# A change to a kernel

A Trainium2 kernel in raw Bass. Each change is traced through the code before it is run; then its result is given, and at the end why.

## The inputs

From the reference program:

~~~python
kernel_name = 'mk_conv_preact_d4_conv_nchw512_r2_dc5b54'
~~~

The reference program's inputs, by name, type and shape:

~~~text
x: float32 [32, 256, 28, 28]
L0_conv_gate_w: float32 [8, 256]
L0_conv_gate_b: float32 [8]
L0_conv_expert_w: float32 [8, 256, 256]
L1_conv_dw_w: float32 [256, 1, 3, 3]
L1_conv_dw_b: float32 [256]
L1_conv_bn1_g: float32 [256]
L1_conv_bn1_b: float32 [256]
L1_conv_bn1_m: float32 [256]
L1_conv_bn1_v: float32 [256]
L1_conv_pw_w: float32 [256, 256, 1, 1]
L1_conv_pw_b: float32 [256]
L1_conv_bn2_g: float32 [256]
L1_conv_bn2_b: float32 [256]
L1_conv_bn2_m: float32 [256]
L1_conv_bn2_v: float32 [256]
L2_conv_Wqkv: float32 [256, 768]
L2_conv_bqkv: float32 [768]
L2_conv_Wln: float32 [256, 256]
L2_conv_bln: float32 [256]
~~~

## The kernel

This version passes the check below. Parts that the changes do not touch are left out, as marked.

~~~python
from contextlib import ExitStack
import concourse.bass as bass
from concourse import mybir
ALU = mybir.AluOpType
ACT = mybir.ActivationFunctionType
F32 = mybir.dt.float32
F32R = mybir.dt.float32r
BF16 = mybir.dt.bfloat16
AX = mybir.AxisListType
P = 128
IMAGES = 32
C = 256
J = C // P
H = W = 28
HW = H * W
HALF = HW // 2
EXPERTS = 8
GROUP = C // 32
TAPS = 9
PH, PW = H + 2, W + 2
TOK = 112
M = HW // TOK
BOX_STEPS = 4
STRIPS = 4
SUB = P // STRIPS
PACKED = EXPERTS // STRIPS
GATE_STEPS = 17
XW = HW + 2
UNROLL = 2
STAGES = 7
PARAMS = ["dw_b", "pw_b", "b_ln", "b_v", "bn1_g", "bn1_b", "bn1_m", "bn1_v", "bn2_g", "bn2_b", "bn2_m", "bn2_v"]
GN_EPS = 1e-5
BN_EPS = 1e-5
DW_BELOW = 3.999999761581421
PW_BELOW = 0.0009999999310821295
DIV_EPS = 1e-7
NORM_EPS = 1e-12
GN_SQ, GN_VAR, GN_R, GN_DONE = 1, 2, 3, 4
class Image:
    def __init__(self, pair, offset):
        self.pair, self.offset = pair, offset
    def __sub__(self, n):
        return Image(self.pair, self.offset - n)
    def __add__(self, n):
        return Image(self.pair, self.offset + n)
    def times(self, per, more=0):
        if self.pair is None:
            return per * self.offset + more
        return self.pair * (per * UNROLL) + (per * self.offset + more)
    @property
    def odd(self):
        return self.offset % 2
    @property
    def active(self):
        return self.pair is not None or 0 <= self.offset < IMAGES
    @property
    def first(self):
        return self.pair is None and self.offset == 0
    @property
    def started(self):
        return self.pair is not None or self.offset >= 0
class Count:
    def __init__(self, sem, per=1):
        self.sem, self.per = sem, per
    def at(self, image, count=None):
        return image.times(self.per, self.per if count is None else count)
class DmaCount:
    def __init__(self, sems):
        self.sems = sems
    def of(self, image):
        return self.sems[image.odd]
    def at(self, image):
        turn = 16 * (image.offset // 2 + 1)
        return turn if image.pair is None else image.pair * 16 + turn
def build(nc, x, gate_wT, gate_b, expert_rows, mix_pattern, dw_w, channel_params, pw_wT, w_qk, b_qk, w_vT, w_ln, group_mean, ident, out):
    with ExitStack() as ctx:
        def sb(name, shape, dt=F32):
            return ctx.enter_context(nc.sbuf_tensor(name, shape, dt))
        def sem(name):
            return ctx.enter_context(nc.semaphore(name))
        def sig(name, per=1):
            return Count(sem(name), per)
# ... lines 83 to 92 left out
        w_out = sb("w_out", [P, 2, J, C], F32R)
        gmean = sb("gmean", [P, P])
        idn = sb("idn", [P, P])
        ones = sb("ones", [P, P])
# ... lines 97 to 105 left out
        bv_ln = sb("bv_ln", [P, C])
# ... lines 107 to 121 left out
        kx_parts = sb("kx_parts", [P, 2, J, C], F32R)
        attn_parts = sb("attn_parts", [P, 2, J, C], F32R)
# ... lines 124 to 156 left out
        qk_eps = sb("qk_eps", [TOK, 2, M])
        qk_rec = sb("qk_rec", [TOK, 2, M])
        k_rec2 = sb("k_rec2", [TOK, M])
        q_nsq = sb("q_nsq", [TOK, M])
        q_norm = sb("q_norm", [TOK, M])
        q_alpha = sb("q_alpha", [TOK, 3, M])
        k_norm = sb("k_norm", [P, J])
        k_inv = sb("k_inv", [P, 2, J])
        k_rows = sb("k_rows", [P, 2, C])
        conv_ps = ctx.enter_context(nc.psum_tensor("conv_ps", [P, 4, 512], F32))
        tile_ps = ctx.enter_context(nc.psum_tensor("tile_ps", [P, 3, 512], F32))
        small_ps = ctx.enter_context(nc.psum_tensor("small_ps", [P, 512], F32))
        held = {name: sem(f"held_{name}") for name in ("dve", "pool", "sp")}
        def hold(eng, name):
            eng.sem_inc(held[name], 1)
        gate_loaded = sem("gate_loaded")
        w_loaded = sem("w_loaded")
        experts_loaded = sem("experts_loaded")
        setup_dve = sem("setup_dve")
# ... lines 176 to 215 left out
        k4_ready = sig("k4_ready")
        xT_mm = sig("xT_mm", 4)
        xT_ready = sig("xT_ready", M)
        kx_mm = sig("kx_mm")
        kx_hi = sig("kx_hi")
        kx_lo = sig("kx_lo")
        ksum_mm = sig("ksum_mm")
        ksum_read = sig("ksum_read")
        knorm_mm = sig("knorm_mm")
        knorm_read = sig("knorm_read")
        kinv_step = sig("kinv_step", 2)
        attn_w_mm = sig("attn_w_mm")
        attn_hi = sig("attn_hi", J)
        attn_lo = sig("attn_lo", J)
        qT_mm = sig("qT_mm", 4)
        qT_hi = sig("qT_hi", 4)
        qT_lo = sig("qT_lo", 4)
        value_mm = sig("value_mm", J)
        attn_mm = sig("attn_mm", J)
        x3_ready = sig("x3_ready", J)
        x3pad_ready = sig("x3pad_ready", J)
        box_step = [sig(f"box_step{j}", BOX_STEPS) for j in range(J)]
        x4_ready = sig("x4_ready", J)
        x_dram = x.rearrange("b (j p) h w -> b p j (h w)", p=P)
        out_dram = out.rearrange("b (j p) h w -> b p j (h w)", p=P)
        def half(j):
            return slice(j * P, (j + 1) * P)
        def split(tile):
            return tile.rearrange("p (a n) -> p a n", a=2)
        def box_operands(j, n):
            inner = x3pad[:, j, 1:1 + H, 1:1 + W]
            sums = row_sums[:, j, 1:1 + H, :]
            return [(sums, x3pad[:, j, 1:1 + H, 0:W], inner),
                    (sums, sums, x3pad[:, j, 1:1 + H, 2:2 + W]),
                    (inner, row_sums[:, j, 0:H, :], sums),
                    (inner, inner, row_sums[:, j, 2:2 + H, :])][n]
        def conv_banks(j):
            return conv_ps[:, 2 * j:2 * j + 2, 0:HALF]
        def run(eng, step):
            first, last = 8, IMAGES - 2
            for t in range(-1, first):
                step(Image(None, t))
            with eng.Fori(first // UNROLL, last // UNROLL) as pair:
                for u in range(UNROLL):
                    step(Image(pair, u))
            for t in range(last, IMAGES + STAGES - 2):
                step(Image(None, t))
        PAIRS = [[2 * b, 2 * b + 1] if 2 * b + 1 < M else [2 * b] for b in range(4)]
        QUADS = [(j, ms) for j in range(J) for ms in ([0, 1, 2, 3], [4, 5, 6])]
        TAP_TURNS = [(j, n) for n in range(TAPS) for j in range(J)]
# ... lines 266 to 282 left out
        GATE_LOADED, LOADED, EXPERTS_LOADED = 16 * len(gate_loads), 16 * len(loads), 16 * PACKED * STRIPS
        @block.sync
        def _(sp):
            sp.dma_start(x0[:, 0, :, 0:HW], x_dram[0]).then_inc(x_loaded.sems[0], 16)
            for dst, src in gate_loads:
                sp.dma_start(dst, src).then_inc(gate_loaded, 16)
            for dst, src in loads:
                sp.dma_start(dst, src).then_inc(w_loaded, 16)
            for g in range(PACKED):
                for s in range(STRIPS):
                    sp.dma_start(expert_sb[:, g, s, :], expert_rows[:, g, s, :]).then_inc(experts_loaded, 16)
            def step(t):
                Z, F = t + 1, t - 5
                if Z.active and (Z.pair is not None or Z.offset > 0):
                    if (Z - 2).active:
                        sp.wait_ge(x1_ready.sem, x1_ready.at(Z - 2))
                        hold(sp, "sp")
                    sp.dma_start(x0[:, Z.odd, :, 0:HW], x_dram[Z.times(1)]).then_inc(x_loaded.of(Z), 16)
                if F.active:
                    sp.wait_ge(x4_ready.sem, x4_ready.at(F))
                    sp.dma_start(out_dram[F.times(1)], x3[:, F.odd]).then_inc(stored.of(F), 16)
# ... lines 304 to 307 left out
        def _(pe):
            def setup():
                pe.wait_ge(w_loaded, LOADED)
                for i in range(J):
                    for d in range(J):
                        mm = nc.tensor.matmul(tile_ps[:, 0, i * C:(i + 1) * C], wvT_sb[:, d, half(i)],
                                              wln_sb[:, d, :], start=(d == 0), stop=(d == J - 1))
                mm.then_inc(setup_pe, 1)
                for o in range(J):
                    for d in range(J):
                        mm = nc.tensor.matmul(tile_ps[:, 1, o:o + 1], wln_sb[:, d, half(o)], bv_col[:, d:d + 1],
                                              start=(d == 0), stop=(d == J - 1))
                for d in range(J):
                    mm = nc.tensor.matmul(tile_ps[:, 2, 0:C], bv_col[:, d:d + 1].to_broadcast([P, P]), wln_sb[:, d, :],
                                          start=(d == 0), stop=(d == J - 1))
                mm.then_inc(setup_pe, 1)
            def setup_done():
                pe.wait_ge(setup_dve, SETUP_DVE)
                pe.wait_ge(bias_moved, 48)
            pe.wait_ge(gate_loaded, GATE_LOADED)
            pe.wait_ge(setup_pool, SETUP_POOL)
            def wait_free(*readers):
                for img, count, k in readers:
                    if img.active:
                        pe.wait_ge(count.sem, count.at(img, k))
                        return
            def group_means(Z, A, C_, E):
# ... lines 335 to 344 left out
                nc.tensor.matmul(small_ps[:, 0:16], gmean[:], gn_in[:].rearrange("p l n -> p (l n)"), start=True,
                                 stop=True).then_inc(gn_mm.sem, 1)
            def gate_logits(A):
                pe.wait_ge(gn_read.sem, gn_read.at(A))
                pe.wait_ge(gate_step.sem, gate_step.at(A, 3))
                for j in range(J):
                    mm = nc.tensor.matmul(small_ps[:, 0:EXPERTS], ones[:], gate_in[:, j, :], start=(j == 0),
                                          stop=(j == J - 1))
                mm.then_inc(gate_mm.sem, 1)
            def conv_tile(j, parts, first=True, last=True):
                for i, (wt, act) in enumerate(parts):
                    for a in range(2):
                        mm = nc.tensor.matmul(conv_ps[:, 2 * j + a, 0:HALF], wt[:, half(j)],
                                              act[:, a * HALF:(a + 1) * HALF],
                                              start=(first and i == 0), stop=(last and i == len(parts) - 1),
                                              skip_group_check=True)
                return mm
            def by_parts(wt, act):
                return [(wt[:, u, i, :], act[:, v, i, :]) for i in range(J) for u, v in ((0, 0), (0, 1), (1, 0))]
            def q_to_channels(E, banks):
                pe.wait_ge(qa_ready.sem, qa_ready.at(E))
                before = [[], [(E, knorm_read, 1)], [(E, qT_lo, 1)], [(E, qT_lo, 2)]]
                for n in banks:
                    j, ms = QUADS[n]
                    wait_free(*before[n])
                    for s, m in enumerate(ms):
                        mm = nc.tensor.transpose(tile_ps[:, QT_BANK[n], s * TOK:(s + 1) * TOK], q2[:, m, half(j)],
                                                 idn[0:TOK, 0:TOK])
                    mm.then_inc(qT_mm.sem, 1)
            def to_tokens(b, bank, source):
                for s, m in enumerate(PAIRS[b]):
                    for i in range(J):
                        mm = nc.tensor.transpose(tile_ps[0:TOK, bank, s * C + i * P:s * C + (i + 1) * P],
                                                 source[:, i, m * TOK:(m + 1) * TOK], idn[:])
                return mm
            def key_sums(D):
                pe.wait_ge(rec_step.sem, rec_step.at(D))
                pe.wait_ge(k4_ready.sem, k4_ready.at(D))
                pe.wait_ge(xT_ready.sem, xT_ready.at(D))
                for n in range(2 * M):
                    m, strip = n % M, n % STRIPS
                    weight, keys, cols = (qk_rec[:, 1, m:m + 1], k2, slice(0, C)) if n < M else (k_rec2[:, m:m + 1], k4, slice(C, 2 * C))
                    mm = nc.tensor.matmul(tile_ps[strip * SUB:(strip + 1) * SUB, KSUM_BANK, cols],
                                          weight.to_broadcast([TOK, SUB]), keys[:, m, :], start=(m < STRIPS),
                                          stop=(m + STRIPS >= M), skip_group_check=True)
                mm.then_inc(ksum_mm.sem, 1)
            def key_norms(E):
                pe.wait_ge(ksum_read.sem, ksum_read.at(E))
                for c in range(J):
                    mm = nc.tensor.matmul(tile_ps[:, KSUM_BANK, c:c + 1], k_rows[:, 1, half(c)], ones[:, 0:1], start=True,
                                          stop=True, skip_group_check=True)
                mm.then_inc(knorm_mm.sem, 1)
            def attention_weights(E):
                pe.wait_ge(kx_lo.sem, kx_lo.at(E))
                pe.wait_ge(ksum_read.sem, ksum_read.at(E))
                for c in range(J):
                    dst = tile_ps[:, ATTN_BANK, c * C:(c + 1) * C]
                    nc.tensor.matmul(dst, k_rows[:, 0, half(c)], bv_ln[:], start=True, stop=False)
                    for i in range(J):
                        for u, v in ((0, 0), (0, 1), (1, 0)):
                            mm = nc.tensor.matmul(dst, kx_parts[:, u, i, half(c)], w_out[:, v, i, :], start=False,
                                                  stop=(i == J - 1 and u == 1))
                mm.then_inc(attn_w_mm.sem, 1)
            def value_out(B, D, E, F, j):
                wait_free((B, x1_ready, j + 1), (D, y_ready, j + 1), (F, x3_ready, j + 1))
                conv_tile(j, by_parts(w_out, xn2_parts), last=False).then_inc(value_mm.sem, 1)
            def attention_out(E, j):
                pe.wait_ge(attn_lo.sem, attn_lo.at(E))
                pe.wait_ge(qT_lo.sem, qT_lo.at(E))
                conv_tile(j, by_parts(attn_parts, qT_parts), first=False).then_inc(attn_mm.sem, 1)
            def pointwise(C_, halves):
                pe.wait_ge(h_ready.sem, h_ready.at(C_))
                pe.wait_ge(pw_masked_ready.sem, pw_masked_ready.at(C_))
                for j in halves:
                    wait_free((C_ - 2, x3_ready, j + 1), (C_ + 1, x1_ready, j + 1))
                    conv_tile(j, [(pw_masked[:, i, :], h[:, C_.odd, i, :]) for i in range(J)]).then_inc(pw_mm.sem, 1)
            def queries_keys(D):
                pe.wait_ge(xn2_lo.sem, xn2_lo.at(D))
                before = [[(D - 1, qT_lo, 3)], [(D - 1, qT_lo, 4)], [(D - 1, attn_lo, J)]
                          ] + [[(D, k2_ready, m - 2)] for m in range(3, M)]
                for m in range(M):
                    wait_free(*before[m])
                    bank = tile_ps[0:TOK, QK_BANK[m], :]
                    nc.tensor.matmul(bank, ones16[:], bqk16[:], start=True, stop=False)
                    for i in range(J):
                        for u, v in ((0, 0), (0, 1), (1, 0)):
                            mm = nc.tensor.matmul(bank, xn2_parts[:, u, i, m * TOK:(m + 1) * TOK], wqk[:, v, i, :],
                                                  start=False, stop=(i == J - 1 and u == 1))
                    mm.then_inc(qk_mm.sem, 1)
            def x2_to_tokens(D, banks):
                pe.wait_ge(xn2_ready.sem, xn2_ready.at(D))
                before = [[(D, k2_ready, 5)], [(D, k2_ready, 6)], [(D, k2_ready, 7)], [(D, xT_ready, 2)]]
                for b in banks:
                    wait_free(*before[b])
                    to_tokens(b, XT_BANK[b], xn2).then_inc(xT_mm.sem, 1)
            def mix_experts(A):
                pe.wait_ge(experts_loaded, EXPERTS_LOADED)
                pe.wait_ge(gate_step.sem, gate_step.at(A))
                for g in range(PACKED):
                    for s in range(STRIPS):
                        mm = nc.tensor.matmul(small_ps[s * SUB:(s + 1) * SUB, :], mix_w[:, g, :], expert_sb[:, g, s, :],
                                              start=(g == 0), stop=(g == PACKED - 1), skip_group_check=True)
                mm.then_inc(mix_mm.sem, 1)
            def mixed_conv(A):
                pe.wait_ge(mean_column.sem, mean_column.at(A))
                pe.wait_ge(mixed_ready.sem, mixed_ready.at(A))
                for j in range(J):
                    wait_free((A - 2, y_ready, j + 1), (A - 1, x1_ready, j + 1))
                    for i in range(J):
                        for a in range(2):
                            more = a
                            mm = nc.tensor.matmul(conv_ps[:, 2 * j + a, 0:HALF + more],
                                                  mixed[:, i * C + j * P:i * C + (j + 1) * P],
                                                  x0[:, A.odd, i, a * HALF:(a + 1) * HALF + more],
                                                  start=(i == 0), stop=(i == J - 1), skip_group_check=True)
                    mm.then_inc(conv0_mm.sem, 1)
            def keys_x(D):
                pe.wait_ge(k2_ready.sem, k2_ready.at(D))
                pe.wait_ge(xT_ready.sem, xT_ready.at(D))
                for i in range(J):
                    for m in range(M):
                        mm = nc.tensor.matmul(tile_ps[:, KX_BANK, i * C:(i + 1) * C], xT[:, m, half(i)], k2[:, m, :],
                                              start=(m == 0), stop=(m == M - 1))
                mm.then_inc(kx_mm.sem, 1)
            def step(t):
                Z, A, B, C_, D, E, F = (t + 1 - n for n in range(STAGES))
# ... lines 471 to 507 left out
        def _(dve):
            setup = [0]
            def did(ins):
                ins.then_inc(setup_dve, 1)
                setup[0] += 1
                dve.wait_ge(setup_dve, setup[0])
            def parts_of(dst, source):
                did(nc.vector.tensor_copy(dst[:, 0], source))
                did(nc.vector.tensor_tensor(dst[:, 1], source, dst[:, 0].bitcast(F32), ALU.subtract))
# ... lines 517 to 552 left out
            def variances(A):
                dve.wait_ge(gn_mm.sem, gn_mm.at(A))
                nc.vector.tensor_copy(gn_avg[:].rearrange("p l n -> p (l n)"), small_ps[:, 0:16]
                                      ).then_inc(gn_read.sem, 1)
                dve.wait_ge(gn_read.sem, gn_read.at(A))
                mean, mean_sq = gn_avg[:, :, 0:2], gn_avg[:, :, 2:4]
                nc.vector.tensor_tensor(gn_sq[:], mean, mean, ALU.mult).then_inc(gn.sem, 1)
                dve.wait_ge(gn.sem, gn.at(A, GN_SQ))
                nc.vector.scalar_tensor_tensor(gn_var[:], mean_sq, GN_EPS, gn_sq[:], ALU.add,
                                               ALU.subtract).then_inc(gn.sem, 1)
            def scales_shifts(A):
                dve.wait_ge(gn_sqrt.sem, gn_sqrt.at(A))
                nc.vector.reciprocal(gn_r[:], gn_sd[:]).then_inc(gn.sem, 1)
                dve.wait_ge(gn.sem, gn.at(A, GN_R))
                nc.vector.scalar_tensor_tensor(gn_s[:], gn_avg[:, :, 0:2], -1.0, gn_r[:], ALU.mult,
                                               ALU.mult).then_inc(gn.sem, 1)
            def gate_logits(A):
                s = gate_step
                dve.wait_ge(gn.sem, gn.at(A))
                nc.vector.scalar_tensor_tensor(pooled[:, 0, :], gn_in[:, 0, 0:2], 1.0 / HW, gn_r[:, 0, :], ALU.mult,
                                               ALU.mult).then_inc(s.sem, 1)
                dve.wait_ge(s.sem, s.at(A, 1))
                nc.vector.tensor_tensor(pooled[:, 1, :], pooled[:, 0, :], gn_s[:, 0, :], ALU.add).then_inc(s.sem, 1)
                dve.wait_ge(s.sem, s.at(A, 2))
                nc.vector.tensor_tensor(gate_in[:], gate_w_sb[:],
                                        pooled[:, 1, :].unsqueeze(2).to_broadcast([P, J, EXPERTS]),
                                        ALU.mult).then_inc(s.sem, 1)
            def sparsemax(A):
# ... lines 581 to 593 left out
                dve.wait_ge(s.sem, s.at(A, 8))
                nc.vector.tensor_tensor(support[:, 1, :], support[:, 0, :], z[:], ALU.mult).then_inc(s.sem, 1)
                dve.wait_ge(s.sem, s.at(A, 9))
                nc.vector.tensor_reduce(tau[:, 0:2], support[:], AX.X, ALU.add).then_inc(s.sem, 1)
                dve.wait_ge(s.sem, s.at(A, 10))
                nc.vector.reciprocal(tau[:, 2:3], tau[:, 0:1]).then_inc(s.sem, 1)
                nc.vector.tensor_scalar(tau[:, 1:2], tau[:, 1:2], -1.0, None, ALU.add).then_inc(s.sem, 1)
                dve.wait_ge(s.sem, s.at(A, 12))
                nc.vector.tensor_tensor(tau[:, 3:4], tau[:, 1:2], tau[:, 2:3], ALU.mult).then_inc(s.sem, 1)
                dve.wait_ge(s.sem, s.at(A, 13))
                nc.vector.tensor_scalar(gate[:, 0, :], z[:], tau[:, 3:4], 0.0, ALU.subtract, ALU.max).then_inc(s.sem, 1)
                dve.wait_ge(s.sem, s.at(A, 14))
                nc.vector.tensor_tensor(gate[:, 1, :], gate[:, 0, :], mix_const[:, 0:EXPERTS], ALU.mult).then_inc(s.sem, 1)
                dve.wait_ge(s.sem, s.at(A, 15))
                nc.vector.tensor_reduce(gate_own[:], gate[:, 1, :].rearrange("p (g k) -> p g k", g=PACKED), AX.X,
                                        ALU.add).then_inc(s.sem, 1)
                dve.wait_ge(s.sem, s.at(A, 16))
                if (A - 1).active:
                    dve.wait_ge(mix_mm.sem, mix_mm.at(A - 1))
                nc.vector.tensor_tensor(mix_w[:], mix_const[:, EXPERTS:].unsqueeze(1).to_broadcast([P, PACKED, SUB]),
                                        gate_own[:].unsqueeze(2).to_broadcast([P, PACKED, SUB]),
                                        ALU.mult).then_inc(s.sem, 1)
            def depthwise(B, turns):
                for j, tap in TAP_TURNS[turns]:
                    if tap == 0:
                        dve.wait_ge(xpad_ready.sem, xpad_ready.at(B, j + 1))
                        if (B - 2).active:
                            dve.wait_ge(pw_mm.sem, pw_mm.at(B - 2))
                    acc = h[:, B.odd, j, :].rearrange("p (h w) -> p h w", w=W)
                    view = xpad[:, j, tap // 3:tap // 3 + H, tap % 3:tap % 3 + W]
                    scalar = dw_sb[:, j, tap:tap + 1]
                    if tap == 0:
                        dve.wait_ge(w_loaded, LOADED)
                        ins = nc.vector.tensor_scalar(acc, view, scalar, None, ALU.mult)
                    else:
                        dve.wait_ge(dw_step[j].sem, dw_step[j].at(B, tap))
                        ins = nc.vector.scalar_tensor_tensor(acc, view, scalar, acc, ALU.mult, ALU.add)
                    ins.then_inc(dw_step[j].sem, 1)
            def h_mask(C_):
                dve.wait_ge(h_over_sum.sem, h_over_sum.at(C_))
                if (C_ - 1).active:
                    dve.wait_ge(pw_masked_ready.sem, pw_masked_ready.at(C_ - 1))
                nc.vector.scalar_tensor_tensor(hmask[:], h_over[:], ones[:, 0:1], zeros[:], ALU.mult,
                                               ALU.is_gt).then_inc(hmask_step.sem, 1)
            def make_x2(C_):
                dve.wait_ge(y_ready.sem, y_ready.at(C_))
                dve.wait_ge(y_over_sum.sem, y_over_sum.at(C_))
                nc.vector.tensor_scalar(ymask[:], y_over[:], 0.0, None, ALU.is_gt).then_inc(ymask_step.sem, 1)
                dve.wait_ge(ymask_step.sem, ymask_step.at(C_))
                for j in range(J):
                    y = x2[:, C_.odd, j, :]
                    nc.vector.scalar_tensor_tensor(y, y, ymask[:, j:j + 1], x1[:, C_.odd, j, :], ALU.mult, ALU.add,
                                                   accum_out=gn_in[:, 2, j:j + 1]).then_inc(x2_ready.sem, 1)
            def make_x1(A):
                if (A - 2).active:
                    dve.wait_ge(x2_ready.sem, x2_ready.at(A - 2))
                for j in range(J):
                    dve.wait_ge(conv0_mm.sem, conv0_mm.at(A, j + 1))
                    shift = conv_ps[:, 2 * j + 1, HALF:HALF + 1]
                    nc.vector.scalar_tensor_tensor(split(x1[:, A.odd, j, :]), conv_banks(j), shift,
                                                   split(x0[:, A.odd, j, 0:HW]), ALU.subtract, ALU.add,
                                                   accum_out=gn_in[:, 1, j:j + 1]).then_inc(x1_ready.sem, 1)
            def make_x3(E):
                if (E - 2).active:
                    dve.wait_ge(stored.of(E - 2), stored.at(E - 2))
                for j in range(J):
                    dve.wait_ge(attn_mm.sem, attn_mm.at(E, j + 1))
                    nc.vector.scalar_tensor_tensor(split(x3[:, E.odd, j, :]), conv_banks(j), b_out[:, j:j + 1],
                                                   split(x2[:, E.odd, j, :]), ALU.add, ALU.add,
                                                   accum_out=gn_in[:, 3, j:j + 1]).then_inc(x3_ready.sem, 1)
            def box_sums(F, steps):
                for n in steps:
                    if n == 0:
                        dve.wait_ge(x3pad_ready.sem, x3pad_ready.at(F, 1))
                        dve.wait_ge(setup_pool, SETUP_POOL)
                    else:
                        dve.wait_ge(box_step[0].sem, box_step[0].at(F, n))
                    dst, a, b = box_operands(0, n)
                    nc.vector.scalar_tensor_tensor(dst, a, ones[:, 0:1], b, ALU.mult, ALU.add).then_inc(box_step[0].sem, 1)
            def make_x4(F):
                for j in range(J):
                    dve.wait_ge(box_step[j].sem, box_step[j].at(F))
                    x4 = x3[:, F.odd, j, :].rearrange("p (h w) -> p h w", w=W)
                    nc.vector.scalar_tensor_tensor(x4, x3pad[:, j, 1:1 + H, 1:1 + W], 1.0 / TAPS, x4, ALU.mult,
                                                   ALU.add).then_inc(x4_ready.sem, 1)
            def q_low(E, quads):
                for n in quads:
                    j, ms = QUADS[n]
                    cols = slice(ms[0] * TOK, (ms[-1] + 1) * TOK)
                    dve.wait_ge(qT_hi.sem, qT_hi.at(E, n + 1))
                    nc.vector.tensor_tensor(qT_parts[:, 1, j, cols], tile_ps[:, QT_BANK[n], 0:len(ms) * TOK],
                                            qT_parts[:, 0, j, cols].bitcast(F32), ALU.subtract).then_inc(qT_lo.sem, 1)
            def key_norms(E):
                dve.wait_ge(knorm_read.sem, knorm_read.at(E))
                nc.vector.tensor_scalar(k_inv[:, 0, :], k_norm[:], NORM_EPS, None, ALU.max).then_inc(kinv_step.sem, 1)
                dve.wait_ge(kinv_step.sem, kinv_step.at(E, 1))
                nc.vector.reciprocal(k_inv[:, 1, :], k_inv[:, 0, :]).then_inc(kinv_step.sem, 1)
            def attention_weights_low(E):
                dve.wait_ge(attn_hi.sem, attn_hi.at(E))
                for c in range(J):
                    nc.vector.scalar_tensor_tensor(attn_parts[:, 1, c, :], tile_ps[:, ATTN_BANK, c * C:(c + 1) * C],
                                                   k_inv[:, 1, c:c + 1], attn_parts[:, 0, c, :].bitcast(F32),
                                                   ALU.mult, ALU.subtract).then_inc(attn_lo.sem, 1)
            def x2_low(D):
                for j in range(J):
                    dve.wait_ge(xn2_hi.sem, xn2_hi.at(D, j + 1))
                    nc.vector.tensor_tensor(xn2_parts[:, 1, j, :], xn2[:, j, :], xn2_parts[:, 0, j, :].bitcast(F32),
                                            ALU.subtract).then_inc(xn2_lo.sem, 1)
            def reciprocal_sums(D):
                dve.wait_ge(k2_ready.sem, k2_ready.at(D))
                nc.vector.tensor_scalar(qk_eps[:], qk_sum[:], DIV_EPS, None, ALU.add).then_inc(rec_step.sem, 1)
                dve.wait_ge(rec_step.sem, rec_step.at(D, 1))
                if (D - 1).active:
                    dve.wait_ge(ksum_mm.sem, ksum_mm.at(D - 1))
                nc.vector.reciprocal(qk_rec[:], qk_eps[:]).then_inc(rec_step.sem, 1)
                dve.wait_ge(rec_step.sem, rec_step.at(D, 2))
                nc.vector.tensor_tensor(k_rec2[:], qk_rec[:, 1, :], qk_rec[:, 1, :], ALU.mult).then_inc(rec_step.sem, 1)
            def q_scales(D):
                dve.wait_ge(q_root.sem, q_root.at(D))
                nc.vector.tensor_scalar(q_alpha[:, 0, :], q_norm[:], NORM_EPS, None, ALU.max).then_inc(alpha_step.sem, 1)
                dve.wait_ge(alpha_step.sem, alpha_step.at(D, 1))
                nc.vector.reciprocal(q_alpha[:, 1, :], q_alpha[:, 0, :]).then_inc(alpha_step.sem, 1)
                dve.wait_ge(alpha_step.sem, alpha_step.at(D, 2))
                nc.vector.scalar_tensor_tensor(q_alpha[:, 2, :], q_alpha[:, 1, :], float(HW) ** -0.5, qk_rec[:, 0, :],
                                               ALU.mult, ALU.mult).then_inc(alpha_step.sem, 1)
            def kx_low(E):
                dve.wait_ge(kx_hi.sem, kx_hi.at(E))
                nc.vector.tensor_tensor(kx_parts[:, 1], tile_ps[:, KX_BANK, :].rearrange("p (i c) -> p i c", i=J),
                                        kx_parts[:, 0].bitcast(F32), ALU.subtract).then_inc(kx_lo.sem, 1)
            def step(t):
                Z, A, B, C_, D, E, F = (t + 1 - n for n in range(STAGES))
# ... lines 725 to 728 left out
                    kx_low(E)
                if A.active:
                    gate_logits(A)
                if E.active:
                    key_norms(E)
                    q_low(E, range(2))
                if B.active:
                    depthwise(B, slice(0, 1))
                if E.active:
                    attention_weights_low(E)
                    q_low(E, range(2, 4))
                if B.active:
                    depthwise(B, slice(1, 2))
                if A.active:
                    sparsemax(A)
                if t.first:
                    setup_weights()
                if D.active:
                    x2_low(D)
                if E.active:
# ... lines 749 to 777 left out
        def _(act):
            def setup():
                act.wait_ge(setup_dve, SETUP_BN)
                nc.scalar.activation(bn_shift[:], bn_tmp[:], ACT.Sqrt).then_inc(setup_act, 1)
                for k in range(3):
                    act.dma_start(bqk16[k:k + 1, :], bqk_parts[:, k, :]).then_inc(bias_moved, 16)
            act.wait_ge(setup_pool, SETUP_POOL)
            def junk_free(*writers):
                for img, count in writers:
                    if img.active:
                        act.wait_ge(count.sem, count.at(img))
                        return
            def deviations(A):
                act.wait_ge(gn.sem, gn.at(A, GN_VAR))
                nc.scalar.activation(gn_sd[:], gn_var[:], ACT.Sqrt).then_inc(gn_sqrt.sem, 1)
            def sum_squares(layer, img, source, ready):
                for j in range(J):
                    act.wait_ge(ready.sem, ready.at(img, j + 1))
                    nc.scalar.activation(junk[:, j * HW:(j + 1) * HW], source[:, j, :], ACT.Square,
                                         accum_out=gn_in[:, layer, 2 + j:3 + j]).then_inc(gn_sums[layer].sem, 1)
            def normalise(A, layer, outs, source, signal):
                act.wait_ge(gn.sem, gn.at(A))
                for j in range(J):
                    nc.scalar.activation(outs[j], source[j], ACT.Identity, bias=gn_s[:, layer, j:j + 1],
                                         scale=gn_r[:, layer, j:j + 1]).then_inc(signal.sem, 1)
            def normalise_x2(A, D):
                if (D - 1).active:
                    act.wait_ge(xT_mm.sem, xT_mm.at(D - 1))
                    act.wait_ge(xn2_lo.sem, xn2_lo.at(D - 1))
                normalise(A, 2, [xn2[:, j, :] for j in range(J)], [x2[:, D.odd, j, :] for j in range(J)], xn2_ready)
            def normalise_x3(A, F):
                if (F - 1).active:
                    act.wait_ge(x4_ready.sem, x4_ready.at(F - 1))
                normalise(A, 3, [x3pad[:, j, 1:1 + H, 1:1 + W] for j in range(J)],
                          [x3[:, F.odd, j, :].rearrange("p (h w) -> p h w", w=W) for j in range(J)], x3pad_ready)
            def mean_columns(A):
                act.wait_ge(gn_read.sem, gn_read.at(A))
                nc.scalar.copy(x0[:, A.odd, :, HW], gn_avg[:, 0, 0:2]).then_inc(mean_column.sem, 1)
            def scaled_mix(A):
                act.wait_ge(gn.sem, gn.at(A))
                act.wait_ge(mix_mm.sem, mix_mm.at(A))
                if (A - 1).active:
                    act.wait_ge(conv0_mm.sem, conv0_mm.at(A - 1))
                for i in range(J):
                    nc.scalar.activation(mixed[:, i * C:(i + 1) * C], small_ps[:, i * C:(i + 1) * C], ACT.Identity,
                                         scale=gn_r[:, 0, i:i + 1]).then_inc(mixed_ready.sem, 1)
            def x0_sum(Z, n):
                func, first = ((ACT.Square, 2), (ACT.Identity, 0))[n // J]
                j = n % J
                if n == 0:
                    act.wait_ge(x_loaded.of(Z), x_loaded.at(Z))
                    if (Z - 1).active:
                        act.wait_ge(gate_step.sem, gate_step.at(Z - 1, 1))
                if n >= J:
                    act.wait_ge(gn_sums[0].sem, gn_sums[0].at(Z, n - J + 1))
                nc.scalar.activation(junk[:, j * HW:(j + 1) * HW], x0[:, Z.odd, j, 0:HW], func,
                                     accum_out=gn_in[:, 0, first + j:first + j + 1]).then_inc(gn_sums[0].sem, 1)
            def q_high(E, quads):
                if (E - 1).active:
                    act.wait_ge(attn_mm.sem, attn_mm.at(E - 1))
                for n in quads:
                    j, ms = QUADS[n]
                    act.wait_ge(qT_mm.sem, qT_mm.at(E, n + 1))
                    nc.scalar.copy(qT_parts[:, 0, j, ms[0] * TOK:(ms[-1] + 1) * TOK],
                                   tile_ps[:, QT_BANK[n], 0:len(ms) * TOK]).then_inc(qT_hi.sem, 1)
            def copy_tokens(D, tiles):
                if (D - 1).active:
                    act.wait_ge(kx_mm.sem, kx_mm.at(D - 1))
                act.wait_ge(rec_step.sem, rec_step.at(D, 2))
                for m in tiles:
                    act.wait_ge(xT_mm.sem, xT_mm.at(D, m // 2 + 1))
                    nc.scalar.activation(xT[:, m, :], tile_ps[0:TOK, XT_BANK[m // 2], m % 2 * C:(m % 2 + 1) * C],
                                         ACT.Identity, scale=qk_rec[:, 1, m:m + 1]).then_inc(xT_ready.sem, 1)
            def key_rows(E):
                if (E - 1).active:
                    act.wait_ge(attn_w_mm.sem, attn_w_mm.at(E - 1))
                act.wait_ge(ksum_mm.sem, ksum_mm.at(E))
                nc.scalar.copy(k_rows[:], tile_ps[:, KSUM_BANK, :].rearrange("p (a c) -> p a c", a=2)).then_inc(ksum_read.sem, 1)
            def key_norms(E):
                act.wait_ge(knorm_mm.sem, knorm_mm.at(E))
                nc.scalar.activation(k_norm[:], tile_ps[:, KSUM_BANK, 0:J], ACT.Sqrt, scale=1.0 / SUB).then_inc(knorm_read.sem, 1)
            def fourth_powers(D):
                act.wait_ge(k2_ready.sem, k2_ready.at(D))
                nc.scalar.activation(k4[:], k2[:], ACT.Square).then_inc(k4_ready.sem, 1)
            def attention_weights_high(E):
                act.wait_ge(attn_w_mm.sem, attn_w_mm.at(E))
                act.wait_ge(kinv_step.sem, kinv_step.at(E))
                for c in range(J):
                    nc.scalar.activation(attn_parts[:, 0, c, :], tile_ps[:, ATTN_BANK, c * C:(c + 1) * C],
                                         ACT.Identity, scale=k_inv[:, 1, c:c + 1]).then_inc(attn_hi.sem, 1)
            def x2_high(D):
                act.wait_ge(xn2_ready.sem, xn2_ready.at(D))
                if (D - 1).active:
                    act.wait_ge(value_mm.sem, value_mm.at(D - 1))
                for j in range(J):
                    nc.scalar.copy(xn2_parts[:, 0, j, :], xn2[:, j, :]).then_inc(xn2_hi.sem, 1)
            def relu_h(B, j):
                act.wait_ge(dw_step[j].sem, dw_step[j].at(B))
                nc.scalar.activation(h[:, B.odd, j, :], h[:, B.odd, j, :], ACT.Relu, bias=bn_shift[:, 0, j:j + 1],
                                     scale=bn_scale[:, 0, j:j + 1]).then_inc(h_ready.sem, 1)
            def sum_over_h(B, j):
                if (B - 1).active:
                    act.wait_ge(hmask_step.sem, hmask_step.at(B - 1))
                    act.wait_ge(h_over_sum.sem, h_over_sum.at(B - 1, j + 1))
                act.wait_ge(h_ready.sem, h_ready.at(B, j + 1))
                nc.scalar.activation(over[:, 0, j, :], h[:, B.odd, j, :], ACT.Relu, bias=below[:, 0:1],
                                     accum_out=h_over[:, j:j + 1]).then_inc(h_over_sum.sem, 1)
            def sum_over_y(C_, j):
                if (C_ - 1).active:
                    act.wait_ge(ymask_step.sem, ymask_step.at(C_ - 1))
                    act.wait_ge(y_over_sum.sem, y_over_sum.at(C_ - 1, j + 1))
                act.wait_ge(y_ready.sem, y_ready.at(C_, j + 1))
                nc.scalar.activation(over[:, 1, j, :], x2[:, C_.odd, j, :], ACT.Relu, bias=below[:, 1:2],
                                     accum_out=y_over[:, j:j + 1]).then_inc(y_over_sum.sem, 1)
            def relu_y(C_, j):
                if (C_ - 2).active:
                    act.wait_ge(x3_ready.sem, x3_ready.at(C_ - 2))
                act.wait_ge(pw_mm.sem, pw_mm.at(C_, j + 1))
                nc.scalar.activation(split(x2[:, C_.odd, j, :]), conv_banks(j), ACT.Relu,
                                     bias=bn_shift[:, 1, j:j + 1],
                                     scale=bn_scale[:, 1, j:j + 1]).then_inc(y_ready.sem, 1)
            def square_qk(D, m):
                if m == 0 and (D - 1).active:
                    act.wait_ge(qT_mm.sem, qT_mm.at(D - 1))
                    act.wait_ge(kx_mm.sem, kx_mm.at(D - 1))
                    act.wait_ge(ksum_mm.sem, ksum_mm.at(D - 1))
                act.wait_ge(qk_mm.sem, qk_mm.at(D, m + 1))
                bank = tile_ps[0:TOK, QK_BANK[m], :]
                nc.scalar.activation(q2[:, m, :], bank[:, 0:C], ACT.Square,
                                     accum_out=qk_sum[:, 0, m:m + 1]).then_inc(q2_ready.sem, 1)
                nc.scalar.activation(k2[:, m, :], bank[:, C:2 * C], ACT.Square,
                                     accum_out=qk_sum[:, 1, m:m + 1]).then_inc(k2_ready.sem, 1)
            def q_norms(D):
                act.wait_ge(rec_step.sem, rec_step.at(D))
                for m in range(M):
                    nc.scalar.activation(junk[0:TOK, m * C:(m + 1) * C], q2[:, m, :], ACT.Square,
                                         scale=qk_rec[:, 0, m:m + 1],
                                         accum_out=q_nsq[:, m:m + 1]).then_inc(q4_ready.sem, 1)
                act.wait_ge(q4_ready.sem, q4_ready.at(D))
                nc.scalar.activation(q_norm[:], q_nsq[:], ACT.Sqrt).then_inc(q_root.sem, 1)
            def scale_q(D):
                act.wait_ge(alpha_step.sem, alpha_step.at(D))
                for m in range(M):
                    nc.scalar.activation(q2[:, m, :], q2[:, m, :], ACT.Identity,
                                         scale=q_alpha[:, 2, m:m + 1]).then_inc(qa_ready.sem, 1)
            def kx_high(E):
                act.wait_ge(kx_mm.sem, kx_mm.at(E))
                if (E - 1).active:
                    act.wait_ge(attn_w_mm.sem, attn_w_mm.at(E - 1))
                nc.scalar.copy(kx_parts[:, 0], tile_ps[:, KX_BANK, :].rearrange("p (i c) -> p i c", i=J)
                               ).then_inc(kx_hi.sem, 1)
            def step(t):
                Z, A, B, C_, D, E, F = (t + 1 - n for n in range(STAGES))
# ... lines 931 to 995 left out
        def _(pool):
# ... lines 997 to 1006 left out
            def normalise_x1(A, B, C_):
                pool.wait_ge(setup_pool, SETUP_POOL)
                pool.wait_ge(gn.sem, gn.at(A))
                if C_.active:
                    for count in dw_step:
                        pool.wait_ge(count.sem, count.at(C_))
                hold(pool, "pool")
                for j in range(J):
                    nc.gpsimd.tensor_scalar(xpad[:, j, 1:1 + H, 1:1 + W],
                                            x1[:, B.odd, j, :].rearrange("p (h w) -> p h w", w=W),
                                            gn_r[:, 1, j:j + 1], gn_s[:, 1, j:j + 1], ALU.mult,
                                            ALU.add).then_inc(xpad_ready.sem, 1)
            def box_sums(F):
                pool.wait_ge(x3pad_ready.sem, x3pad_ready.at(F))
                for n in range(BOX_STEPS):
                    if n:
                        pool.wait_ge(box_step[1].sem, box_step[1].at(F, n))
                    nc.gpsimd.tensor_tensor(*box_operands(1, n), ALU.add).then_inc(box_step[1].sem, 1)
            def mask_weights(C_):
                if (C_ - 1).active:
                    pool.wait_ge(pw_mm.sem, pw_mm.at(C_ - 1))
                pool.wait_ge(w_loaded, LOADED)
                pool.wait_ge(hmask_step.sem, hmask_step.at(C_))
                hold(pool, "pool")
                for j in range(J):
                    nc.gpsimd.tensor_scalar(pw_masked[:, j, :], pw_sb[:, j, :], hmask[:, j:j + 1], 0.0, ALU.mult,
                                            ALU.add).then_inc(pw_masked_ready.sem, 1)
            def step(t):
                Z, A, B, C_, D, E, F = (t + 1 - n for n in range(STAGES))
                if B.active:
                    normalise_x1(A, B, C_)
                if F.active:
                    box_sums(F)
                if C_.active:
                    mask_weights(C_)
            run(pool, step)
SETUP_PARTS = 12 + 6 + 5
SETUP_BN = SETUP_PARTS + 2
SETUP_DVE = SETUP_BN + 10 + 2 + 2 + 2
SETUP_POOL = 10
QT_BANK, KSUM_BANK, ATTN_BANK = [0, 2, 0, 2], 2, 1
XT_BANK, QK_BANK, KX_BANK = [2, 1, 0, 2], [0, 2, 1, 0, 2, 1, 0], 1
def kernel(x, L0_conv_gate_w, L0_conv_gate_b, L0_conv_expert_w, L1_conv_dw_w, L1_conv_dw_b, L1_conv_bn1_g,
# ... lines 1050 to 1081 left out
    t = {name: nc.dram_tensor(name, a.shape, mybir.dt.from_np(a.dtype), kind="ExternalInput").ap()
         for name, a in arrays.items()}
    out = nc.dram_tensor("out", (IMAGES, C, H, W), F32, kind="ExternalOutput").ap()
# ... lines 1085 to 1088 left out
~~~

## The check

Each version is built for the chip and then run in the instruction-level simulator with its race detector on. The run must end, and the outputs must be finite and agree with the reference within bounds. A version can fail by a data race, a semaphore race, a deadlock, NaN or inf, wrong values, a read of memory that it has not written, or a refusal by the build. The simulator fills memory that was never written with NaN and refuses most reads of bytes that still belong to an earlier tile.

## Change 1, to the kernel above

~~~diff
--- before.py
+++ after.py
@@ -163,6 +163,8 @@
         k_norm = sb("k_norm", [P, J])
         k_inv = sb("k_inv", [P, 2, J])
         k_rows = sb("k_rows", [P, 2, C])
+        k_total = sb("k_total", [P, J])
+        attn_full = sb("attn_full", [P, J, C])
         conv_ps = ctx.enter_context(nc.psum_tensor("conv_ps", [P, 4, 512], F32))
         tile_ps = ctx.enter_context(nc.psum_tensor("tile_ps", [P, 3, 512], F32))
         small_ps = ctx.enter_context(nc.psum_tensor("small_ps", [P, 512], F32))
@@ -222,9 +224,10 @@
         ksum_mm = sig("ksum_mm")
         ksum_read = sig("ksum_read")
         knorm_mm = sig("knorm_mm")
-        knorm_read = sig("knorm_read")
+        knorm_read = sig("knorm_read", 2)
         kinv_step = sig("kinv_step", 2)
         attn_w_mm = sig("attn_w_mm")
+        attn_sum = sig("attn_sum", J)
         attn_hi = sig("attn_hi", J)
         attn_lo = sig("attn_lo", J)
         qT_mm = sig("qT_mm", 4)
@@ -363,7 +366,7 @@
                 return [(wt[:, u, i, :], act[:, v, i, :]) for i in range(J) for u, v in ((0, 0), (0, 1), (1, 0))]
             def q_to_channels(E, banks):
                 pe.wait_ge(qa_ready.sem, qa_ready.at(E))
-                before = [[], [(E, knorm_read, 1)], [(E, qT_lo, 1)], [(E, qT_lo, 2)]]
+                before = [[], [(E, knorm_read, 2)], [(E, qT_lo, 1)], [(E, qT_lo, 2)]]
                 for n in banks:
                     j, ms = QUADS[n]
                     wait_free(*before[n])
@@ -390,20 +393,19 @@
                 mm.then_inc(ksum_mm.sem, 1)
             def key_norms(E):
                 pe.wait_ge(ksum_read.sem, ksum_read.at(E))
-                for c in range(J):
-                    mm = nc.tensor.matmul(tile_ps[:, KSUM_BANK, c:c + 1], k_rows[:, 1, half(c)], ones[:, 0:1], start=True,
-                                          stop=True, skip_group_check=True)
+                for n in range(2):
+                    for c in range(J):
+                        mm = nc.tensor.matmul(tile_ps[:, KSUM_BANK, n * J + c:n * J + c + 1], k_rows[:, n, half(c)],
+                                              ones[:, 0:1], start=True, stop=True, skip_group_check=True)
                 mm.then_inc(knorm_mm.sem, 1)
             def attention_weights(E):
                 pe.wait_ge(kx_lo.sem, kx_lo.at(E))
-                pe.wait_ge(ksum_read.sem, ksum_read.at(E))
                 for c in range(J):
                     dst = tile_ps[:, ATTN_BANK, c * C:(c + 1) * C]
-                    nc.tensor.matmul(dst, k_rows[:, 0, half(c)], bv_ln[:], start=True, stop=False)
                     for i in range(J):
                         for u, v in ((0, 0), (0, 1), (1, 0)):
-                            mm = nc.tensor.matmul(dst, kx_parts[:, u, i, half(c)], w_out[:, v, i, :], start=False,
-                                                  stop=(i == J - 1 and u == 1))
+                            mm = nc.tensor.matmul(dst, kx_parts[:, u, i, half(c)], w_out[:, v, i, :],
+                                                  start=(i == 0 and u == v == 0), stop=(i == J - 1 and u == 1))
                 mm.then_inc(attn_w_mm.sem, 1)
             def value_out(B, D, E, F, j):
                 wait_free((B, x1_ready, j + 1), (D, y_ready, j + 1), (F, x3_ready, j + 1))
@@ -420,7 +422,7 @@
                     conv_tile(j, [(pw_masked[:, i, :], h[:, C_.odd, i, :]) for i in range(J)]).then_inc(pw_mm.sem, 1)
             def queries_keys(D):
                 pe.wait_ge(xn2_lo.sem, xn2_lo.at(D))
-                before = [[(D - 1, qT_lo, 3)], [(D - 1, qT_lo, 4)], [(D - 1, attn_lo, J)]
+                before = [[(D - 1, qT_lo, 3)], [(D - 1, qT_lo, 4)], [(D - 1, attn_sum, J)]
                           ] + [[(D, k2_ready, m - 2)] for m in range(3, M)]
                 for m in range(M):
                     wait_free(*before[m])
@@ -688,10 +690,17 @@
                 nc.vector.tensor_scalar(k_inv[:, 0, :], k_norm[:], NORM_EPS, None, ALU.max).then_inc(kinv_step.sem, 1)
                 dve.wait_ge(kinv_step.sem, kinv_step.at(E, 1))
                 nc.vector.reciprocal(k_inv[:, 1, :], k_inv[:, 0, :]).then_inc(kinv_step.sem, 1)
+            def attention_weights_sum(E):
+                dve.wait_ge(knorm_read.sem, knorm_read.at(E, 1))
+                dve.wait_ge(attn_w_mm.sem, attn_w_mm.at(E))
+                for c in range(J):
+                    nc.vector.scalar_tensor_tensor(attn_full[:, c, :], bv_ln[:], k_total[:, c:c + 1],
+                                                   tile_ps[:, ATTN_BANK, c * C:(c + 1) * C], ALU.mult,
+                                                   ALU.add).then_inc(attn_sum.sem, 1)
             def attention_weights_low(E):
-                dve.wait_ge(attn_hi.sem, attn_hi.at(E))
                 for c in range(J):
-                    nc.vector.scalar_tensor_tensor(attn_parts[:, 1, c, :], tile_ps[:, ATTN_BANK, c * C:(c + 1) * C],
+                    dve.wait_ge(attn_hi.sem, attn_hi.at(E, c + 1))
+                    nc.vector.scalar_tensor_tensor(attn_parts[:, 1, c, :], attn_full[:, c, :],
                                                    k_inv[:, 1, c:c + 1], attn_parts[:, 0, c, :].bitcast(F32),
                                                    ALU.mult, ALU.subtract).then_inc(attn_lo.sem, 1)
             def x2_low(D):
@@ -735,8 +744,9 @@
                 if B.active:
                     depthwise(B, slice(0, 1))
                 if E.active:
+                    attention_weights_sum(E)
+                    q_low(E, range(2, 4))
                     attention_weights_low(E)
-                    q_low(E, range(2, 4))
                 if B.active:
                     depthwise(B, slice(1, 2))
                 if A.active:
@@ -850,21 +860,25 @@
                                          ACT.Identity, scale=qk_rec[:, 1, m:m + 1]).then_inc(xT_ready.sem, 1)
             def key_rows(E):
                 if (E - 1).active:
-                    act.wait_ge(attn_w_mm.sem, attn_w_mm.at(E - 1))
+                    act.wait_ge(knorm_mm.sem, knorm_mm.at(E - 1))
                 act.wait_ge(ksum_mm.sem, ksum_mm.at(E))
                 nc.scalar.copy(k_rows[:], tile_ps[:, KSUM_BANK, :].rearrange("p (a c) -> p a c", a=2)).then_inc(ksum_read.sem, 1)
             def key_norms(E):
                 act.wait_ge(knorm_mm.sem, knorm_mm.at(E))
-                nc.scalar.activation(k_norm[:], tile_ps[:, KSUM_BANK, 0:J], ACT.Sqrt, scale=1.0 / SUB).then_inc(knorm_read.sem, 1)
+                if (E - 1).active:
+                    act.wait_ge(attn_sum.sem, attn_sum.at(E - 1))
+                nc.scalar.copy(k_total[:], tile_ps[:, KSUM_BANK, 0:J]).then_inc(knorm_read.sem, 1)
+                nc.scalar.activation(k_norm[:], tile_ps[:, KSUM_BANK, J:2 * J], ACT.Sqrt, scale=1.0 / SUB).then_inc(knorm_read.sem, 1)
             def fourth_powers(D):
                 act.wait_ge(k2_ready.sem, k2_ready.at(D))
                 nc.scalar.activation(k4[:], k2[:], ACT.Square).then_inc(k4_ready.sem, 1)
             def attention_weights_high(E):
-                act.wait_ge(attn_w_mm.sem, attn_w_mm.at(E))
                 act.wait_ge(kinv_step.sem, kinv_step.at(E))
+                if (E - 1).active:
+                    act.wait_ge(attn_mm.sem, attn_mm.at(E - 1))
                 for c in range(J):
-                    nc.scalar.activation(attn_parts[:, 0, c, :], tile_ps[:, ATTN_BANK, c * C:(c + 1) * C],
-                                         ACT.Identity, scale=k_inv[:, 1, c:c + 1]).then_inc(attn_hi.sem, 1)
+                    act.wait_ge(attn_sum.sem, attn_sum.at(E, c + 1))
+                    nc.scalar.activation(attn_parts[:, 0, c, :], attn_full[:, c, :], ACT.Identity, scale=k_inv[:, 1, c:c + 1]).then_inc(attn_hi.sem, 1)
             def x2_high(D):
                 act.wait_ge(xn2_ready.sem, xn2_ready.at(D))
                 if (D - 1).active:
~~~

### Trace

1. The diff, hunk by hunk.
- Buffers: `k_total` [P, 2] and `attn_full` [P, 2, 256] F32 are added in SBUF, 8 + 2048 bytes per partition.
- Semaphores: `knorm_read` counts 2 per image, and `attn_sum` counts 2.
- PE `q_to_channels`: bank 2 waits `(E, knorm_read, 2)`.
- PE `key_norms`: four one-column matmuls write bank 2, columns 0 to 3.
- PE `attention_weights`: the bias matmul from `k_rows` and its `ksum_read` wait go, and `start` moves.
- PE `queries_keys`: m = 2, bank 1, waits `attn_sum` instead of `attn_lo`.
- DVE: `attention_weights_sum` is new, and the low part reads `attn_full` and waits per c. The step order becomes sum, `q_low(2,4)`, low.
- ACT: `key_rows` waits `knorm_mm`. `key_norms` writes `k_total` and `k_norm`. The high part reads `attn_full` and waits `kinv_step`, `attn_mm(E-1)` and `attn_sum`.

2. Is the algebra kept? The old bias term was the sum over p of `k_rows[p,0,c] * bv_ln[p,n]`. The setup matmul producing tile_ps bank 2 uses `bv_col[:, d:d + 1].to_broadcast([P, P])`, so every output partition has the same row. The final scaling into `bv_ln` is left out. With equal rows the old term is (sum over p of `k_rows[p,0,c]`) times `bv_ln[n]`. The new n = 0 matmuls put that sum at channel c's partition in column c. `k_total * bv_ln + psum` is thus the same number, whatever constant factor the row carries.

3. Columns of the small product: n = 0 gives columns 0 and 1, n = 1 gives 2 and 3. ACT reads `0:J` into `k_total` and `J:2 * J` into the square root. `k_rows[:, 1]` held the fourth-power sums before and still does. Each matmul has `start=True`. The Trainium skill's PSUM page says that this clears bits of the bank and leaves data, so the earlier columns survive, and none accumulates later.

4. Accumulation in bank 1: for each c the first of six matmuls has i = 0, u = v = 0, hence `start=True`; the next five add, and (i = 1, u = 1) stops. The start for c = 1 clears bits of the c = 0 columns, whose group is already finished. No later matmul adds to them.

5. Counts by hand. For image 0, `knorm_read` reaches 1 after `k_total` and 2 after `k_norm`. The DVE sum waits 1, while its `key_norms` and PE bank 2 wait 2. For image 9 these are 19 and 20; for image 31, 63 and 64. In the loop, `Count.at` uses `per` 2 and pair multiplier 4. `attn_sum` for image 9 is 19 then 20, matching two increments.

6. Could ACT overwrite `k_rows` before its readers finish? `attention_weights` no longer reads it, and its only readers are PE `key_norms` matmuls. ACT rewrites it after `knorm_mm.at(E - 1)`, whose increment sits on the last of the four. The Trainium skill's TensorE page has matmuls finish in program order. Closed there.

7. Could `attention_weights` enter bank 1 early without `ksum_read`? Bank 1's preceding content is the kx product. ACT's `kx_high` read precedes DVE's `kx_low` through `kx_hi`, and PE still waits `kx_lo`. The dropped wait protected bank 2 and `k_rows`, which `key_norms` covers with its own `ksum_read` wait.

8. Bank 1 release: the attention product's only reader is now the DVE sum; ACT's high part and the low part read SBUF. Both reads finish before `attn_sum.at(D - 1, J)`, which `queries_keys` awaits at m = 2. Bank 1 next takes m = 5 behind it, and transpose b = 1 behind `k2_ready` 6. Bank 2 with two reads by ACT is held by count 2 before transposes n = 1.

9. Reuse of `k_total`: ACT waits `attn_sum.at(E - 1)` before rewriting it. Its first write for image 0 precedes the DVE read by `knorm_read.at(E, 1)`. `k_norm` is rewritten after ACT's earlier `kinv_step.at(E - 1)` wait in the high part.

10. Reuse of `attn_full`: the sum for E follows DVE's wait on `attn_hi(E-1, 2)`, so ACT reads are finished. The DVE low reads of E-1 finish before `attn_lo`, then `attn_mm`, which DVE awaits in `make_x3`. Read after write: ACT waits `attn_sum.at(E, c + 1)`; DVE low waits `attn_hi.at(E, c + 1)`, which follows that same increment. The same chain carries `kinv_step` for `k_inv`. This matters because the VectorE page of the Trainium skill says that queue order does not protect a same-engine read after write.

11. `attn_parts` reuse: ACT's high write waits `attn_mm.at(E - 1)` with count 2, so both PE consumers of E-1 are done; these themselves followed `attn_lo`. DVE's write of part 1 follows `attn_hi`. Both parts are ordered.

12. `bv_ln` is now read on DVE. Its writer is in left-out setup. The DVE setup calls wait through `did`, and `setup_weights()` runs at t = 0 while E is first active at t = 4. No printed line contradicts availability.

13. Does the new dependence make a cycle? DVE runs `key_norms(E)`, `q_low(E, 0..1)`, depthwise tap 0, then the sum. ACT's high now needs the sum, hence `qT_hi` 1 and 2. If ACT issued high before its first two `q_high` copies, both would stop. ACT's step is left out, so that order cannot be decided; an order matching DVE's (first two quads, then the weights) is free of the cycle.

14. The other way round: if ACT issues `q_high` 2 and 3 before high, DVE takes `q_low(2,4)` before low and needs no `attn_hi`. If high comes first, its sum is already issued. PE's transposes 2 and 3 need `qT_lo` 1 and 2, both before the sum. Depthwise tap 0 needs Pool's normalisation, which needs `gn(A)`, already awaited in `gate_logits`. No cycle appears among printed lines.

15. Operand rules: the sum takes SBUF `bv_ln`, a pointer scalar and one PSUM tensor; the VectorE limit of one PSUM tensor is kept. All start at partition 0. `attn_parts` stays F32R written by ACT and DVE as before. Growth is about 2 KiB; the full total cannot be formed.

16. Weighing: no printed line leaves an access unordered, and the values agree. The riskiest new access is the rewriting of `attn_full`, closed by `attn_hi(E-1, 2)` for ACT's reads and by `attn_mm` for DVE's own low reads. The remaining doubt is a hang through ACT's unprinted order. The forecast is a pass.

Verdict before the run: it passes the check (chance of passing: 81 in 100).

### Result

The version passed the check.

## Why change 1 passed

A near version failed with a data race:

~~~text
PsumBankConflict: PSUM bank conflict (core 0): DVE READ(tile_ps) and the earlier PE WRITE(tile_ps) both use PSUM bank 5, partitions 0-31, and nothing orders them: the earlier instruction is PE instruction #229 and engine DVE is only synchronized with PE instructions through #223.
Prior Instruction I-490 :  PE Matmult out=[dt.float32@tile_ps_set+768:[[1536, 128], [1, 256]]] in=[dt.float32r@w_out_set+256:[[1024, 128], [1, 256]], dt.float32r@kx_parts_set+896:[[1024, 128], [1, 128]]] start_tensor_calc=False stop_tensor_calc=True tile_size=(128, 128) tile_position=(0, 0)  update:S[attn_w_mm]++1
[cut]
~~~

From that version to this one:

~~~diff
--- before.py
+++ after.py
@@ -227,5 +227,5 @@
         knorm_read = sig("knorm_read", 2)
         kinv_step = sig("kinv_step", 2)
-        attn_w_mm = sig("attn_w_mm", J)
+        attn_w_mm = sig("attn_w_mm")
         attn_sum = sig("attn_sum", J)
         attn_hi = sig("attn_hi", J)
@@ -406,6 +406,6 @@
                         for u, v in ((0, 0), (0, 1), (1, 0)):
                             mm = nc.tensor.matmul(dst, kx_parts[:, u, i, half(c)], w_out[:, v, i, :],
-                                                  start=(i == 0 and u == v), stop=(i == J - 1 and u == 1))
-                    mm.then_inc(attn_w_mm.sem, 1)
+                                                  start=(i == 0 and u == v == 0), stop=(i == J - 1 and u == 1))
+                mm.then_inc(attn_w_mm.sem, 1)
             def value_out(B, D, E, F, j):
                 wait_free((B, x1_ready, j + 1), (D, y_ready, j + 1), (F, x3_ready, j + 1))
@@ -693,6 +693,6 @@
             def attention_weights_sum(E):
                 dve.wait_ge(knorm_read.sem, knorm_read.at(E, 1))
+                dve.wait_ge(attn_w_mm.sem, attn_w_mm.at(E))
                 for c in range(J):
-                    dve.wait_ge(attn_w_mm.sem, attn_w_mm.at(E, c + 1))
                     nc.vector.scalar_tensor_tensor(attn_full[:, c, :], bv_ln[:], k_total[:, c:c + 1],
                                                    tile_ps[:, ATTN_BANK, c * C:(c + 1) * C], ALU.mult,
~~~

The weak point is the first read of PSUM by `attention_weights_sum`. Both 256-column halves of the attention product lie in one bank: `conv_ps` takes banks 0 to 3, so `ATTN_BANK` = 1 of `tile_ps` is bank 5. If DVE reads half c = 0 while PE writes half c = 1, the columns are disjoint but the bank is shared.

The passing version prevents this with a single `mm.then_inc(attn_w_mm.sem, 1)` after both halves, awaited once by `dve.wait_ge(attn_w_mm.sem, attn_w_mm.at(E))` before either sum.

The near version incremented per half and waited `attn_w_mm.at(E, c + 1)`. Its message shows DVE synchronized through PE #223 and colliding with #229. The gap is six matmuls, exactly one half. The write offset 768 = 512 + 256 is half c = 1, and `kx_parts` offset 896 with `w_out` offset 256 is that half's last matmul (i = 1, u = 1, v = 0). So the unordered read is likely the c = 0 sum; the DVE instruction is cut.

The deciding rule, ordering by bank and quadrant rather than by address, comes from the message and from the Trainium skill's PSUM page. The `start` edit is inert: (1, 1) is not among the pairs.

On a chip. No chip run of this version is shown, and a pass in the simulator leaves that open.

The trace in hindsight. The forecast was right. Step 8 comes closest, since it makes the DVE sum the sole reader of the attention product in bank 1, but it examines only the bank's release. No step says that one increment follows both halves, so the near version's hazard is never closed, and step 16 names `attn_full` as the riskiest access instead. Step 7 is false in "The dropped wait protected bank 2 and `k_rows`": `attention_weights` writes only bank 1, so there the wait guarded only its `k_rows` read. The other recounted numbers hold, among them 19 and 20 for image 9, and 2048 + 8 bytes. Steps 12, 13 and 14 rest on left-out lines, as does the place of `make_x3` in step 10. The pass settles the doubt over ACT's order and the `bv_ln` writer in the simulator.

To carry over. When a new reader on another engine takes slices of a PSUM bank, check that its wait covers the producer's last matmul into that bank and quadrant, not only the slice read, or that the later matmuls there wait for the reader.
